# A change to a kernel

A Trainium2 kernel in Tile for eight cores. Each change is traced through the code before it is run; then its result is given, and at the end why.

## The inputs

From the reference program:

~~~python
kernel_name = 'mk_adj_resnorm_d4_adj_r2_09accc'
~~~

The reference program's inputs, by name, type and shape, before any split over the cores:

~~~text
x: bfloat16 [16, 512, 128]
adj: bfloat16 [512, 512]
L0_gnn_node_vec1: bfloat16 [512, 10]
L0_gnn_node_vec2: bfloat16 [10, 512]
L0_gnn_W: bfloat16 [896, 128]
L0_gnn_b: bfloat16 [128]
L1_gnn_W1: bfloat16 [256, 128]
L1_gnn_b1: bfloat16 [256]
L1_gnn_g1: bfloat16 [256]
L1_gnn_be1: bfloat16 [256]
L1_gnn_W2: bfloat16 [128, 256]
L1_gnn_b2: bfloat16 [128]
L1_gnn_g2: bfloat16 [128]
L1_gnn_be2: bfloat16 [128]
L2_gnn_Wg0: bfloat16 [128, 128]
L2_gnn_bg0: bfloat16 [128]
L2_gnn_Wg1: bfloat16 [128, 128]
L2_gnn_bg1: bfloat16 [128]
L2_gnn_Wih: bfloat16 [4, 512, 128]
L2_gnn_Whh: bfloat16 [4, 512, 128]
L2_gnn_bih: bfloat16 [4, 512]
L2_gnn_bhh: bfloat16 [4, 512]
L3_gnn_alpha_train: bfloat16 [512]
L3_gnn_w: bfloat16 [128, 128]
L3_gnn_d: bfloat16 [128]
L3_gnn_fc_in_w: bfloat16 [128, 128]
L3_gnn_fc_in_b: bfloat16 [128]
~~~

## The kernel

This version passes the check below. Parts that the changes do not touch are left out, as marked.

~~~python
import math
from contextlib import ExitStack
from concourse import mybir
BF = mybir.dt.bfloat16
F32 = mybir.dt.float32
I32 = mybir.dt.int32
ALU = mybir.AluOpType
ACTF = mybir.ActivationFunctionType
AX = mybir.AxisListType
def input_shard_spec():
    return {"x": (("core_a", "core_b", "hbm"), None, None)}
def kernel(tc, ins, outs):
    nc = tc.nc
    out = outs[0]
    GROUPS = [list(range(8))]
    DT = 1.0 / 8.0
    EPS = 1e-5
    S128 = math.sqrt(128.0)
    V, A, P, TE = nc.vector, nc.scalar, nc.gpsimd, nc.tensor
    mm = nc.tensor.matmul
    GATE = [2, 0, 1, 3]
    with ExitStack() as es:
        sb = es.enter_context(tc.sbuf_pool(name="sb", bufs=1))
        wk = es.enter_context(tc.sbuf_pool(name="wk", bufs=2))
        pp = es.enter_context(tc.psum_pool(name="pp", bufs=1))
        es.enter_context(tc.manual_schedule())
        cnt = [0]
        def T(shape, dt, name):
            return sb.tile(shape, dt, name=name)
        def PS(bank, shape=(128, 512), dt=F32):
            cnt[0] += 1
            return pp.tile(list(shape), dt, name="ps%d" % cnt[0], offset=2048 * bank)
        A_sb = T([128, 4, 512], BF, "A_sb")
        xr = T([128, 2, 4, 128], BF, "xr")
        nv1 = T([128, 4, 10], BF, "nv1")
        nv2 = T([10, 512], BF, "nv2")
        W0 = T([128, 7, 128], BF, "W0")
# ... lines 38 to 41 left out
        Wihn = T([128, 4, 4, 128], BF, "Wihn")
        Whhn = T([128, 3, 4, 128], BF, "Whhn")
        w3 = T([128, 128], BF, "w3")
        fc = T([128, 128], BF, "fc")
        alp = T([128, 4], BF, "alp")
        b8 = T([128, 4, 128], BF, "b8")
# ... lines 48 to 56 left out
        idn = T([128, 128], BF, "idn")
        ones = T([128, 128], BF, "ones")
        nones = T([128, 1], BF, "nones")
        E4 = T([128, 4, 512], BF, "E4")
        V.memset(idn[:], 0.0)
        onesw = T([128, 512], BF, "onesw")
        V.memset(ones[:], 1.0)
        V.memset(onesw[:], 1.0)
        V.memset(E4[:], 0.0)
        V.memset(nones[:], -1.0)
        V.memset(b8[:], 0.0)
        P.affine_select(out=idn[:], in_=idn[:], compare_op=ALU.not_equal, fill=1.0, base=0,
                        pattern=[[-1, 128]], channel_multiplier=1)
        Cm = T([128, 128], BF, "Cm")
        P.tensor_scalar(Cm[:], idn[:], -1.0 / 128.0, None, ALU.add)
        P.affine_select(out=E4[:], in_=E4[:], compare_op=ALU.not_equal, fill=1.0, base=0,
                        pattern=[[1, 4], [-1, 512]], channel_multiplier=4)
        def col(name, j, n=1):
            nc.sync.dma_start(out=cols[:, j:j + n], in_=ins[name][:].rearrange("(c p) -> p c", p=128))
# ... lines 76 to 96 left out
        bg0c, bg1c, d3c, fcbc = cols[:, 7:8], cols[:, 8:9], cols[:, 9:10], cols[:, 10:11]
        def bc(ap, n=128):
            return ap.to_broadcast([128, n])
        def rep4(ap, k=4):
            return ap.unsqueeze(1).to_broadcast([ap.shape[0], k, 128])
        def rb(ap):
            return ap.unsqueeze(2).to_broadcast([128, ap.shape[1], 128])
        def warm(bank, n, w=512):
            p = PS(bank)
            for _ in range(n):
                mm(p[:, 0:w], lhsT=ones[:], rhs=onesw[:, 0:w], start=True, stop=True)
        warm(7, 4)
        nv1T = T([10, 4, 128], BF, "nv1T")
# ... lines 110 to 112 left out
        V.tensor_copy(out=nv1T[:], in_=p[0:10])
        mx = T([128, 4], F32, "mx")
        nmx = T([128, 4], F32, "nmx")
        ssum = T([128, 4], F32, "ssum")
        zs = []
# ... lines 118 to 124 left out
        def expo(t):
            e = wk.tile([128, 512], BF, name="e")
            A.activation(e[:], zs[t][:], ACTF.Exp, bias=nmx[:, t:t + 1], accum_out=ssum[:, t:t + 1])
        AT = T([128, 4, 512], BF, "AT")
        pA = [PS(b, (128, 4, 128), BF) for b in (5, 6, 7, 0)]
        for t in range(4):
            for u in range(4):
                TE.transpose(pA[u][:, t, :], A_sb[:, t, u::4], idn[:])
        def evA(eng, u):
            eng(out=AT[:, u, :].rearrange("q (p t) -> q t p", t=4), in_=pA[u][:])
        expo(0)
# ... lines 136 to 142 left out
        xT = T([128, 2, 512], BF, "xT")
# ... lines 144 to 147 left out
        A.copy(out=xT[:, 0, :].rearrange("q (p t) -> q t p", t=4), in_=p[:, 0])
        pxT = p
        def bcast(cl, name, bank, eng):
            p = PS(bank)
            for t in range(4):
                mm(p[:], lhsT=bc(cl[:, t:t + 1]), rhs=E4[:, t, :], start=(t == 0), stop=(t == 3))
            r = T([128, 512], BF, name)
            eng(out=r[:], in_=p[:])
            return r
        wt = T([128, 5, 128], F32, "wt")
        P.tensor_add(out=wt[:, 0, :], in0=W0[:, 0, :], in1=idn[:])
        P.tensor_add(out=wt[:, 1:3, :], in0=W0[:, 1:3, :], in1=W0[:, 3:5, :])
        P.tensor_copy(out=wt[:, 3:5, :], in_=W0[:, 5:7, :])
        dj = T([128, 4, 128], BF, "dj")
        for t in range(4):
            P.tensor_mul(out=dj[:, t, :], in0=A_sb[:, t, t::4], in1=idn[:])
        wm = T([128, 5], F32, "wm")
        V.tensor_reduce(out=wm[:], in_=wt[:], op=ALU.add, axis=AX.X)
        V.tensor_scalar(wm[:], wm[:], -1.0 / 128.0, None, ALU.mult)
        Wc = T([128, 5, 128], BF, "Wc")
        P.tensor_tensor(out=Wc[:], in0=wt[:], in1=rb(wm[:]), op=ALU.add)
        AE = T([128, 4, 512], BF, "AE")
        for u in range(4):
            P.tensor_add(out=AE[:, u, :], in0=AT[:, u, :], in1=E4[:, u, :])
        rs = T([128, 4], F32, "rs")
        V.reciprocal(rs[:], ssum[:])
        a4 = T([128, 4], BF, "a4")
        V.tensor_mul(out=a4[:], in0=ssum[:], in1=rs[:])
        V.tensor_copy(out=xT[:, 1, :].rearrange("q (p t) -> q t p", t=4), in_=pxT[:, 1])
        s_bc = T([128, 512], BF, "s_bc")
# ... lines 178 to 180 left out
        A.copy(out=s_bc[:], in_=p[:])
        pd = PS(4, (128, 4))
# ... lines 183 to 188 left out
        a_bc = bcast(a4, "a_bc", 3, A.copy)
        lnd = T([128, 4], F32, "lnd")
        dinv = T([128, 4], F32, "dinv")
        dinvb = T([128, 4], BF, "dinvb")
# ... lines 193 to 195 left out
        scl = T([128, 4, 2, 512], BF, "scl")
        for b in range(2):
            V.tensor_mul(out=scl[:, 0, b], in0=xT[:, b], in1=s_bc[:])
            V.tensor_mul(out=scl[:, 1, b], in0=scl[:, 0, b], in1=s_bc[:])
            V.tensor_mul(out=scl[:, 2, b], in0=xT[:, b], in1=a_bc[:])
            V.tensor_mul(out=scl[:, 3, b], in0=scl[:, 2, b], in1=a_bc[:])
        WihT = T([128, 4, 4, 128], BF, "WihT")
        WhhT = T([128, 3, 4, 128], BF, "WhhT")
        idf = T([128, 128], F32, "idf")
        wTf = T([128, 2, 128], F32, "wTf")
        dcl = T([128, 1], F32, "dcl")
        idc = T([128, 128], F32, "idc")
        M1 = T([128, 128], F32, "M1")
        M2 = T([128, 128], F32, "M2")
        M4 = T([128, 128], F32, "M4")
        Q = T([128, 9, 128], F32, "Q")
        fcf = T([128, 128], F32, "fcf")
        fcbf = T([128, 1], F32, "fcbf")
        ImM = T([128, 128], F32, "ImM")
        S = T([128, 8, 128], F32, "S")
        Fb = T([128, 9, 128], F32, "Fb")
        G = T([128, 9, 128], BF, "G")
        bin9 = T([128, 9], F32, "bin9")
        bef = T([128, 9, 128], F32, "bef")
        bet = T([128, 9, 128], BF, "bet")
        ind = T([128, 4, 256], BF, "ind")
        icol = T([128, 4], BF, "icol")
        Dg0 = T([128, 128], BF, "Dg0")
        ale = T([128, 4], F32, "ale")
        alcb = T([128, 4], BF, "alcb")
        PT = T([128, 4, 512], BF, "PT")
        tmpP = T([128, 4, 512], BF, "tmpP")
        CB = [float(math.comb(8, a)) for a in range(9)]
        def f_tr(W, D, q, bank, eng):
            p = PS(bank, (128, 4, 128), BF)
            for s in range(4):
                TE.transpose(p[:, s, :], W[:, q, GATE[s], :], idn[:])
            eng(out=D[:, q], in_=p[:])
        def f_c0():
            P.tensor_copy(out=idf[:], in_=idn[:])
            P.tensor_scalar(idc[:], idf[:], 1.0 - DT, None, ALU.mult)
            P.tensor_scalar(Q[:, 0, :], idf[:], -1.0 / 128.0, None, ALU.add)
            P.tensor_scalar(S[:, 7, :], Q[:, 0, :], DT, None, ALU.mult)
            P.tensor_copy(out=fcf[:], in_=fc[:])
            P.tensor_scalar(dcl[:], d3c, 0.0, 1.0, ALU.max, ALU.min)
            for a in range(9):
                P.memset(bin9[:, a:a + 1], CB[a])
        def f_m1():
            p = PS(1, (128, 128), BF)
            TE.transpose(p[:], w3[:], idn[:])
            A.copy(out=wTf[:, 0, :], in_=p[:])
            A.mul(wTf[:, 1, :], p[:], dcl[:, 0:1])
        def f_m2():
            p = PS(2, (128, 128))
            mm(p[:], lhsT=wTf[:, 1, :], rhs=wTf[:, 0, :], start=True, stop=True)
            V.scalar_tensor_tensor(out=M1[:], in0=p[:], scalar=DT, in1=idc[:], op0=ALU.mult, op1=ALU.add)
            P.tensor_sub(out=ImM[:], in0=idf[:], in1=M1[:])
            P.tensor_copy(out=fcbf[:], in_=fcbc)
        def f_a():
            p = PS(3, (128, 2, 128))
            mm(p[:, 0, :], lhsT=M1[:], rhs=Q[:, 0, :], start=True, stop=True, skip_group_check=True)
            mm(p[:, 1, :], lhsT=M1[:], rhs=M1[:], start=True, stop=True, skip_group_check=True)
            A.copy(out=Q[:, 1, :], in_=p[:, 0, :])
            A.copy(out=M2[:], in_=p[:, 1, :])
        def f_b():
            p = PS(5, (128, 3, 128))
            mm(p[:, 0:2, :], lhsT=M2[:], rhs=Q[:, 0:2, :], start=True, stop=True, skip_group_check=True)
            mm(p[:, 2, :], lhsT=M2[:], rhs=M2[:], start=True, stop=True, skip_group_check=True)
            A.copy(out=Q[:, 2:4, :], in_=p[:, 0:2, :])
            A.copy(out=M4[:], in_=p[:, 2, :])
        def f_c():
            p = PS(5, (128, 4, 128))
            mm(p[:], lhsT=M4[:], rhs=Q[:, 0:4, :], start=True, stop=True)
            A.copy(out=Q[:, 4:8, :], in_=p[:])
        def f_d():
            p = PS(6, (128, 128))
            mm(p[:], lhsT=M4[:], rhs=Q[:, 4, :], start=True, stop=True)
            V.tensor_copy(out=Q[:, 8, :], in_=p[:])
        def f_S(a, bank):
            p = PS(bank, (128, 128))
            mm(p[:], lhsT=ImM[:], rhs=S[:, a, :], start=True, stop=True)
            V.scalar_tensor_tensor(out=S[:, a - 1, :], in0=Q[:, 8 - a, :], scalar=DT * CB[a], in1=p[:],
                                   op0=ALU.mult, op1=ALU.add)
            if a == 1:
                P.tensor_add(out=S[:, 0, :], in0=S[:, 0, :], in1=Q[:, 0, :])
        def f_F(i, bank, eng):
            p = PS(bank, (128, 3, 128))
            mm(p[:], lhsT=fcf[:], rhs=Q[:, 3 * i:3 * i + 3, :], start=True, stop=True)
            eng(out=Fb[:, 3 * i:3 * i + 3, :], in_=p[:])
        def f_G(a):
            if a == 8:
                P.tensor_copy(out=G[:, 8, :], in_=Fb[:, 0, :])
            else:
                P.tensor_scalar(Fb[:, 8 - a, :], Fb[:, 8 - a, :], CB[a], None, ALU.mult)
                P.tensor_add(out=G[:, a, :], in0=Fb[:, 8 - a, :], in1=S[:, a, :])
        def f_B(i, bank, eng):
            p = PS(bank, (128, 3, 128))
            mm(p[:], lhsT=bc(fcbf[:]), rhs=Q[:, 3 * i:3 * i + 3, :], start=True, stop=True)
            eng(out=bef[:, 3 * i:3 * i + 3, :], in_=p[:])
            P.tensor_tensor(out=bet[:, 3 * i:3 * i + 3, :], in0=bef[:, 3 * i:3 * i + 3, :],
                            in1=rb(bin9[:, 3 * i:3 * i + 3]), op=ALU.mult)
        def f_al():
            A.activation(ale[:], alp[:], ACTF.Exp, scale=-1.0)
            V.tensor_scalar(ale[:], ale[:], 1.0, None, ALU.add)
            V.reciprocal(ale[:], ale[:])
            V.tensor_scalar(alcb[:], ale[:], 0.5 * DT, None, ALU.mult)
        def f_ind():
            P.tensor_add(out=icol[:], in0=idn[:, 0:4], in1=idn[:, 4:8])
            for s in range(4):
                P.tensor_copy(out=ind[:, s, :], in_=bc(icol[:, GATE[s]:GATE[s] + 1], 256))
            P.tensor_mul(out=Dg0[:], in0=idn[:], in1=bc(bg0c))
        def f_PT(u):
            P.tensor_sub(out=tmpP[:, u, :], in0=AT[:, u, :], in1=E4[:, u, :])
            P.tensor_mul(out=PT[:, u, :], in0=tmpP[:, u, :], in1=al_bc[:])
        x1 = T([128, 2, 4, 128], BF, "x1")
        x1d = T([128, 2, 4, 128], BF, "x1d")
        pl0 = [PS(5, (128, 4, 128)), PS(6, (128, 4, 128))]
        for b in range(2):
            mm(pl0[b][:], lhsT=bc(b0c), rhs=rep4(Cm[:]), start=True, stop=False, skip_group_check=True)
        def l0mm(b, ks):
            for k in ks:
                for t in range(4):
                    src = xT[:, b, t::4] if k == 0 else scl[:, k - 1, b, t::4]
                    mm(pl0[b][:, t, :], lhsT=src, rhs=Wc[:, k, :], start=False, stop=(t == 3 and k == 4),
                       skip_group_check=True)
# ... lines 321 to 323 left out
        di_bc = bcast(dinvb, "di_bc", 7, A.copy)
        AH = T([128, 4, 512], BF, "AH")
        for u in range(4):
            P.tensor_mul(out=AH[:, u, :], in0=AE[:, u, :], in1=di_bc[:])
        l0mm(0, (3, 4))
        l0mm(1, (1, 2, 3, 4))
# ... lines 330 to 334 left out
        f_c0()
        def sumsq(p, n, eng, name):
            if eng is A:
                ss = T([128, n], F32, "ss" + name)
                for t in range(n):
                    j2 = wk.tile([128, 128], BF, name="j2a")
                    A.activation(j2[:], p[:, t, :], ACTF.Square, accum_out=ss[:, t:t + 1])
                return ss[:], 1.0 / 128.0
            st = T([128, n, 6], F32, "st" + name)
            mv = T([128, n, 2], F32, "mv" + name)
            for t in range(n):
                V.bn_stats(out=st[:, t, :], in_=p[:, t, :])
            for t in range(n):
                V.bn_aggr(out=mv[:, t, :], in_=st[:, t, :])
            return mv[:, :, 1], 1.0
        def rstd_act(r, ss, scale, n, name):
            l = wk.tile([128, n], F32, name="ln" + name)
            A.activation(l[:], ss, ACTF.Ln, scale=scale, bias=EPS)
            A.activation(r, l[:], ACTF.Exp, scale=-0.5)
        r0 = [T([128, 4], F32, "rl0_%d" % b) for b in range(2)]
# ... lines 355 to 360 left out
        A.copy(out=W12T[:], in_=pW12[:])
        f_m1()
        f_m2()
        f_a()
        warm(1, 3)
# ... lines 366 to 369 left out
        agT = T([128, 2, 512], BF, "agT")
        pag = [PS(7), PS(0)]
        for b in range(2):
            for u in range(4):
                mm(pag[b][:], lhsT=x1d[:, b, u, :], rhs=AH[:, u, :], start=(u == 0), stop=(u == 3))
            A.copy(out=agT[:, b, :], in_=pag[b][:])
        h1p = {}
        st1 = T([128, 2, 2, 6], F32, "st1")
        for b in range(2):
            for c in range(2):
                p = PS(1 + 2 * b + c)
# ... lines 381 to 383 left out
        for c in range(2):
            V.bn_aggr(out=snd1[:, c, 1:3], in_=st1[:, c, :, :])
        for b in range(2):
            for t in range(4):
                A.mul(x1[:, b, t, :], pl0[b][:, t, :], r0[b][:, t:t + 1])
        def send(snd, n, name):
            rcv = T([128, 8, n, 3], F32, name)
            with tc.collective(replica_groups=GROUPS, shared_outs=[rcv[:]], sems=1) as cc:
                inc = cc.remote_dma_broadcast_einops(rcv[:].rearrange("p r c k -> p r (c k)"),
                                                     snd[:].rearrange("p c k -> p (c k)"),
                                                     remote_sem=cc.sems[0], repeat="R p f -> S p R f")
                cc.wait_inc(cc.sems[0], inc, acquire=[rcv[:]])
            return rcv
        def bn_scale(rcv, n, gam, bet, name):
            mv = T([128, n, 2], F32, name + "mv")
            for c in range(n):
                V.bn_aggr(out=mv[:, c, :], in_=rcv[:, :, c, :])
            rstd = T([128, n], F32, name + "r")
            l = T([128, n], F32, name + "l")
            A.activation(l[:], mv[:, :, 1], ACTF.Ln, bias=EPS)
            A.activation(rstd[:], l[:], ACTF.Exp, scale=-0.5)
            sc = T([128, n], F32, name + "sc")
            nsc = T([128, n], F32, name + "nsc")
            sh = T([128, n], F32, name + "sh")
            V.scalar_tensor_tensor(out=nsc[:], in0=rstd[:], scalar=-1.0, in1=gam, op0=ALU.mult, op1=ALU.mult)
            V.tensor_mul(out=sc[:], in0=rstd[:], in1=gam)
            for c in range(n):
                V.scalar_tensor_tensor(out=sh[:, c:c + 1], in0=mv[:, c, 0:1], scalar=nsc[:, c:c + 1],
                                       in1=bet[:, c:c + 1], op0=ALU.mult, op1=ALU.add)
            return sc, sh
        rcv1 = send(snd1, 2, "rcv1")
        f_S(7, 0)
        f_b()
        f_tr(Wihn, WihT, 0, 6, A.copy)
        f_tr(Wihn, WihT, 1, 7, A.copy)
        f_c()
        warm(0, 2)
# ... lines 421 to 435 left out
        V.bn_aggr(out=snd2[:, 0, 1:3], in_=st2[:])
        rcv2 = send(snd2, 1, "rcv2")
        px2 = [PS(1, (128, 4, 128)), PS(2, (128, 4, 128))]
        for b in range(2):
            mm(px2[b][:], lhsT=idn[:], rhs=x1[:, b], start=True, stop=False, skip_group_check=True)
        f_ind()
        f_d()
        f_F(0, 3, V.tensor_copy)
        f_F(1, 4, V.tensor_copy)
        f_F(2, 5, V.tensor_copy)
        sc2, sh2 = bn_scale(rcv2, 1, g2c, be2c, "e2")
        SC = T([128, 128], BF, "SC")
        DC = T([128, 128], BF, "DC")
        V.tensor_scalar(SC[:], Cm[:], sc2[:, 0:1], None, ALU.mult)
        V.tensor_scalar(DC[:], Cm[:], sh2[:, 0:1], None, ALU.mult)
        f_al()
        for b in range(2):
            f_tr(Wihn, WihT, 2 + b, 6 + b, V.tensor_copy)
        warm(0, 2)
# ... lines 455 to 460 left out
        ssx = [sumsq(px2[0], 4, A, "x2"), sumsq(px2[1], 4, V, "x2")]
# ... lines 462 to 464 left out
        hT = T([128, 2, 512], BF, "hT")
# ... lines 466 to 468 left out
        pa = [PS(0), PS(3)]
# ... lines 470 to 473 left out
        f_S(6, 5)
        f_S(5, 6)
        pb = [PS(4), PS(7)]
# ... lines 477 to 480 left out
        al_bc = bcast(alcb, "al_bc", 5, V.tensor_copy)
        f_S(4, 6)
        pc = [PS(1, (128, 4, 128)), PS(2, (128, 4, 128))]
# ... lines 484 to 488 left out
        f_S(3, 5)
        for q in range(3):
            f_tr(Whhn, WhhT, q, 6, V.tensor_copy)
        A.preload_act_table_set("sigmoid_and_others")
        pe = [PS(0), PS(3)]
# ... lines 494 to 500 left out
        f_S(2, 5)
        f_S(1, 6)
        for u in range(4):
            f_PT(u)
        for a in range(8, -1, -1):
            f_G(a)
        HB = T([128, 2, 512], BF, "HB")
# ... lines 508 to 517 left out
        NU = len(units[0])
        def pre(b, i):
            if i >= NU:
                return
            u = units[b][i]
            n, q, k = u["n"], u["q"], u["k"]
            if n == 128:
                g = PS(2 * b + i % 2, (128, 4, 128))
            else:
                g = PS(2 * (2 * b + i % 2), (128, 4, 256))
            u["g"] = g
            if n == 128:
                mm(g[:], lhsT=b8[:, q, :], rhs=ind[:, :, 0:n], start=True, stop=False, skip_group_check=True)
            else:
                mm(g[:, 0:2, 0:n], lhsT=b8[:, q, :], rhs=ind[:, 0:2, 0:n], start=True, stop=False,
                   skip_group_check=True)
                s = 3 if k == 0 else 2
                mm(g[:, s:4, 0:n], lhsT=b8[:, q, :], rhs=ind[:, s:4, 0:n], start=True, stop=False,
                   skip_group_check=True)
            if k > 0:
                for j in range(4):
                    mm(g[:, j, 0:n], lhsT=WihT[:, q, j, :], rhs=u["x"], start=False, stop=False, skip_group_check=True)
        def rec(b, i):
            u = units[b][i]
            g, n, q, k = u["g"], u["n"], u["q"], u["k"]
            for j in ((0, 1, 2, 3) if k else (0, 1, 3)):
                if k:
                    mm(g[:, j, 0:n], lhsT=WhhT[:, q - 1, j, :], rhs=units[b][i - 1]["h"], start=False,
                       stop=True, skip_group_check=True)
                else:
                    mm(g[:, j, 0:n], lhsT=WihT[:, q, j, :], rhs=u["x"], start=False, stop=True, skip_group_check=True)
        def gates(b, i):
            u = units[b][i]
            g, n, k = u["g"], u["n"], u["k"]
            gt = wk.tile([128, 256], BF, name="gt%d" % b)
            sg = wk.tile([128, 3, 256], BF, name="sg%d" % b)
            u["sg"] = sg
            A.activation(gt[:, 0:n], g[:, 0, 0:n], ACTF.Tanh)
            e = 3 if k else 2
            A.activation(sg[:, 0:e - 1, 0:n], g[:, 1:e, 0:n], ACTF.Sigmoid)
            c = wk.tile([128, 256], BF, name="c%d" % b)
            u["c"] = c
            if k:
                fcv = wk.tile([128, 256], BF, name="fc%d" % b)
                V.tensor_mul(out=c[:, 0:n], in0=sg[:, 0, 0:n], in1=gt[:, 0:n])
                V.tensor_mul(out=fcv[:, 0:n], in0=sg[:, 1, 0:n], in1=units[b][i - 1]["c"][:, 0:n])
                V.tensor_add(out=c[:, 0:n], in0=c[:, 0:n], in1=fcv[:, 0:n])
            else:
                V.tensor_mul(out=c[:, 0:n], in0=sg[:, 0, 0:n], in1=gt[:, 0:n])
        def outp(b, i):
            u = units[b][i]
            g, n = u["g"], u["n"]
            sg = u["sg"]
            A.activation(sg[:, 2, 0:n], g[:, 3, 0:n], ACTF.Sigmoid)
            tcn = wk.tile([128, 256], BF, name="tc%d" % b)
            A.activation(tcn[:, 0:n], u["c"][:, 0:n], ACTF.Tanh)
            if u["last"]:
                V.tensor_mul(out=u["dst"], in0=sg[:, 2, 0:n], in1=tcn[:, 0:n])
            else:
                h = wk.tile([128, 256], BF, name="h%d" % b)
                V.tensor_mul(out=h[:, 0:n], in0=sg[:, 2, 0:n], in1=tcn[:, 0:n])
                u["h"] = h[:, 0:n]
        x3 = T([128, 2, 4, 128], BF, "x3")
        x3T = T([128, 2, 4, 128], BF, "x3T")
        mh = T([128, 8], F32, "mh")
        P.memset(mh[:], -0.5)
        st3 = T([128, 2, 4, 6], F32, "st3")
        mv3 = T([128, 2, 4, 2], F32, "mv3")
        ve3 = T([128, 2, 4], F32, "ve3")
        r3 = T([128, 2, 4], F32, "r3")
        p3 = {}
        def l_mm(b, ts, bank):
            p3[b, ts] = PS(bank, (128, len(ts), 128))
            for i, t in enumerate(ts):
                p = p3[b, ts][:, i, :]
                mm(p, lhsT=idn[:], rhs=x2[:, b, t, :], start=(i == 0), stop=False, skip_group_check=True)
                mm(p, lhsT=HB[:, b, t::4], rhs=Cm[:], start=False, stop=(i == len(ts) - 1), skip_group_check=True)
        def l_st(b, ts, t):
            V.bn_stats(out=st3[:, b, t, :], in_=p3[b, ts][:, t - ts[0], :])
        def l_ag(b, t):
            V.bn_aggr(out=mv3[:, b, t, :], in_=st3[:, b, t, :])
        def l_no(b, ts, t):
            V.tensor_scalar(x3[:, b, t, :], p3[b, ts][:, t - ts[0], :], r3[:, b, t:t + 1], None, ALU.mult)
        def l_tr(b, ts, bank, eng):
            p = PS(bank, (128, len(ts), 128), BF)
            for i, t in enumerate(ts):
                TE.transpose(p[:, i, :], x3[:, b, t, :], idn[:])
            eng(out=x3T[:, b, ts[0]:ts[-1] + 1, :], in_=p[:])
        T012, T3 = (0, 1, 2), (3,)
        pre(0, 0)
        pre(1, 0)
        for i in range(NU):
# ... lines 610 to 615 left out
            if i == 7:
                l_mm(0, T012, 4)
                l_mm(1, T012, 5)
            if i == 8:
                l_st(1, T012, 0)
                l_st(1, T012, 1)
            if i == 10:
                l_no(0, T012, 2)
                l_no(1, T012, 0)
                l_no(1, T012, 1)
            outp(0, i)
            outp(1, i)
            if i == 7:
                for t in T012:
                    l_st(0, T012, t)
                f_B(0, 6, V.tensor_copy)
            if i == 8:
                l_st(1, T012, 2)
                for b in range(2):
                    for t in T012:
                        l_ag(b, t)
                P.tensor_scalar(ve3[:, :, 0:3], mv3[:, :, 0:3, 1], EPS, None, ALU.add)
                P.tensor_tensor(out=r3[:, :, 0:3], in0=ve3[:, :, 0:3], in1=mh[:, 0:6].rearrange("p (b t) -> p b t", b=2),
                                op=ALU.pow)
                f_B(1, 7, V.tensor_copy)
            if i == 9:
                f_B(2, 6, V.tensor_copy)
                l_no(0, T012, 0)
                l_no(0, T012, 1)
        A.preload_act_table_set("natural_log_exp_and_others")
        l_mm(0, T3, 0)
        l_mm(1, T3, 1)
# ... lines 648 to 651 left out
        l_no(1, T012, 2)
        l_tr(0, T012, 6, V.tensor_copy)
# ... lines 654 to 657 left out
        l_tr(0, T3, 7, A.copy)
        l_tr(1, T012, 6, A.copy)
# ... lines 660 to 663 left out
        for b in range(2):
            Zp = None
            for a in range(8, -1, -1):
                base = 4 * b + 2 * (a % 2)
                ps = [PS(base + h, (128, 2, 128)) for h in range(2)]
                def tl(t):
                    return ps[t // 2][:, t % 2, :]
# ... lines 671 to 680 left out
                Z = wk.tile([128, 4, 128], BF if a > 0 else F32, name="Z%d" % (a > 0))
# ... lines 682 to 686 left out
            for t in range(4):
                j2 = wk.tile([128, 128], BF, name="j3%d" % (t % 2))
# ... lines 689 to 708 left out
~~~

## The check

Each version is built for the chip and then run in the instruction-level simulator with its race detector on. The run must end, and the outputs must be finite and agree with the reference within bounds. A version can fail by a data race, a semaphore race, a deadlock, NaN or inf, wrong values, a read of memory that it has not written, or a refusal by the build. The simulator fills memory that was never written with NaN and refuses most reads of bytes that still belong to an earlier tile. Tile gives a tile its slot at its first write; tiles of one tag take their slots in the order in which the code first writes them, while other ready work may be reordered; a deadlock over slots is found when the kernel is built.

## Change 1, to the kernel above

~~~diff
--- before.py
+++ after.py
@@ -58,10 +58,10 @@
         ones = T([128, 128], BF, "ones")
         nones = T([128, 1], BF, "nones")
         E4 = T([128, 4, 512], BF, "E4")
+        onesw = T([128, 512], BF, "onesw")
         V.memset(idn[:], 0.0)
-        onesw = T([128, 512], BF, "onesw")
+        V.memset(onesw[:], 1.0)
         V.memset(ones[:], 1.0)
-        V.memset(onesw[:], 1.0)
         V.memset(E4[:], 0.0)
         V.memset(nones[:], -1.0)
         V.memset(b8[:], 0.0)
@@ -101,104 +101,6 @@
             return ap.unsqueeze(1).to_broadcast([ap.shape[0], k, 128])
         def rb(ap):
             return ap.unsqueeze(2).to_broadcast([128, ap.shape[1], 128])
-        def warm(bank, n, w=512):
-            p = PS(bank)
-            for _ in range(n):
-                mm(p[:, 0:w], lhsT=ones[:], rhs=onesw[:, 0:w], start=True, stop=True)
-        warm(7, 4)
-        nv1T = T([10, 4, 128], BF, "nv1T")
-        p = PS(0, (128, 4, 128), BF)
-        for t in range(4):
-            TE.transpose(p[0:10, t, :], nv1[:, t, :], idn[:])
-        V.tensor_copy(out=nv1T[:], in_=p[0:10])
-        mx = T([128, 4], F32, "mx")
-        nmx = T([128, 4], F32, "nmx")
-        ssum = T([128, 4], F32, "ssum")
-        zs = []
-        for t in range(4):
-            p = PS(1 + t)
-            mm(p[:], lhsT=nv1T[:, t, :], rhs=nv2[:], start=True, stop=True)
-            z = T([128, 512], F32, "z%d" % t)
-            V.tensor_scalar(z[:], p[:], 0.0, 0.0, ALU.max, ALU.max, accum_out=mx[:, t:t + 1])
-            V.tensor_scalar(nmx[:, t:t + 1], mx[:, t:t + 1], -1.0, None, ALU.mult)
-            zs.append(z)
-        def expo(t):
-            e = wk.tile([128, 512], BF, name="e")
-            A.activation(e[:], zs[t][:], ACTF.Exp, bias=nmx[:, t:t + 1], accum_out=ssum[:, t:t + 1])
-        AT = T([128, 4, 512], BF, "AT")
-        pA = [PS(b, (128, 4, 128), BF) for b in (5, 6, 7, 0)]
-        for t in range(4):
-            for u in range(4):
-                TE.transpose(pA[u][:, t, :], A_sb[:, t, u::4], idn[:])
-        def evA(eng, u):
-            eng(out=AT[:, u, :].rearrange("q (p t) -> q t p", t=4), in_=pA[u][:])
-        expo(0)
-        expo(1)
-        evA(A.copy, 0)
-        expo(2)
-        evA(A.copy, 1)
-        expo(3)
-        evA(V.tensor_copy, 2)
-        evA(V.tensor_copy, 3)
-        xT = T([128, 2, 512], BF, "xT")
-        p = PS(1, (128, 2, 4, 128), BF)
-        for b in range(2):
-            for t in range(4):
-                TE.transpose(p[:, b, t, :], xr[:, b, t, :], idn[:])
-        A.copy(out=xT[:, 0, :].rearrange("q (p t) -> q t p", t=4), in_=p[:, 0])
-        pxT = p
-        def bcast(cl, name, bank, eng):
-            p = PS(bank)
-            for t in range(4):
-                mm(p[:], lhsT=bc(cl[:, t:t + 1]), rhs=E4[:, t, :], start=(t == 0), stop=(t == 3))
-            r = T([128, 512], BF, name)
-            eng(out=r[:], in_=p[:])
-            return r
-        wt = T([128, 5, 128], F32, "wt")
-        P.tensor_add(out=wt[:, 0, :], in0=W0[:, 0, :], in1=idn[:])
-        P.tensor_add(out=wt[:, 1:3, :], in0=W0[:, 1:3, :], in1=W0[:, 3:5, :])
-        P.tensor_copy(out=wt[:, 3:5, :], in_=W0[:, 5:7, :])
-        dj = T([128, 4, 128], BF, "dj")
-        for t in range(4):
-            P.tensor_mul(out=dj[:, t, :], in0=A_sb[:, t, t::4], in1=idn[:])
-        wm = T([128, 5], F32, "wm")
-        V.tensor_reduce(out=wm[:], in_=wt[:], op=ALU.add, axis=AX.X)
-        V.tensor_scalar(wm[:], wm[:], -1.0 / 128.0, None, ALU.mult)
-        Wc = T([128, 5, 128], BF, "Wc")
-        P.tensor_tensor(out=Wc[:], in0=wt[:], in1=rb(wm[:]), op=ALU.add)
-        AE = T([128, 4, 512], BF, "AE")
-        for u in range(4):
-            P.tensor_add(out=AE[:, u, :], in0=AT[:, u, :], in1=E4[:, u, :])
-        rs = T([128, 4], F32, "rs")
-        V.reciprocal(rs[:], ssum[:])
-        a4 = T([128, 4], BF, "a4")
-        V.tensor_mul(out=a4[:], in0=ssum[:], in1=rs[:])
-        V.tensor_copy(out=xT[:, 1, :].rearrange("q (p t) -> q t p", t=4), in_=pxT[:, 1])
-        s_bc = T([128, 512], BF, "s_bc")
-        p = PS(2)
-        for u in range(4):
-            mm(p[:], lhsT=ones[:], rhs=AT[:, u, :], start=(u == 0), stop=(u == 3))
-        A.copy(out=s_bc[:], in_=p[:])
-        pd = PS(4, (128, 4))
-        for t in range(4):
-            for u in range(4):
-                mm(pd[:, t:t + 1], lhsT=AT[:, u, t::4], rhs=ones[:, 0:1], start=(u == 0), stop=False)
-            for u in range(4):
-                mm(pd[:, t:t + 1], lhsT=A_sb[:, u, t::4], rhs=ones[:, 0:1], start=False, stop=False)
-            mm(pd[:, t:t + 1], lhsT=dj[:, t, :], rhs=nones[:], start=False, stop=True)
-        a_bc = bcast(a4, "a_bc", 3, A.copy)
-        lnd = T([128, 4], F32, "lnd")
-        dinv = T([128, 4], F32, "dinv")
-        dinvb = T([128, 4], BF, "dinvb")
-        A.activation(lnd[:], pd[:], ACTF.Ln, bias=1.0)
-        A.activation(dinvb[:], lnd[:], ACTF.Exp, scale=-0.5)
-        A.activation(dinv[:], lnd[:], ACTF.Exp, scale=-0.5)
-        scl = T([128, 4, 2, 512], BF, "scl")
-        for b in range(2):
-            V.tensor_mul(out=scl[:, 0, b], in0=xT[:, b], in1=s_bc[:])
-            V.tensor_mul(out=scl[:, 1, b], in0=scl[:, 0, b], in1=s_bc[:])
-            V.tensor_mul(out=scl[:, 2, b], in0=xT[:, b], in1=a_bc[:])
-            V.tensor_mul(out=scl[:, 3, b], in0=scl[:, 2, b], in1=a_bc[:])
         WihT = T([128, 4, 4, 128], BF, "WihT")
         WhhT = T([128, 3, 4, 128], BF, "WhhT")
         idf = T([128, 128], F32, "idf")
@@ -236,21 +138,12 @@
             P.tensor_scalar(idc[:], idf[:], 1.0 - DT, None, ALU.mult)
             P.tensor_scalar(Q[:, 0, :], idf[:], -1.0 / 128.0, None, ALU.add)
             P.tensor_scalar(S[:, 7, :], Q[:, 0, :], DT, None, ALU.mult)
-            P.tensor_copy(out=fcf[:], in_=fc[:])
-            P.tensor_scalar(dcl[:], d3c, 0.0, 1.0, ALU.max, ALU.min)
             for a in range(9):
                 P.memset(bin9[:, a:a + 1], CB[a])
-        def f_m1():
-            p = PS(1, (128, 128), BF)
-            TE.transpose(p[:], w3[:], idn[:])
-            A.copy(out=wTf[:, 0, :], in_=p[:])
-            A.mul(wTf[:, 1, :], p[:], dcl[:, 0:1])
         def f_m2():
             p = PS(2, (128, 128))
             mm(p[:], lhsT=wTf[:, 1, :], rhs=wTf[:, 0, :], start=True, stop=True)
             V.scalar_tensor_tensor(out=M1[:], in0=p[:], scalar=DT, in1=idc[:], op0=ALU.mult, op1=ALU.add)
-            P.tensor_sub(out=ImM[:], in0=idf[:], in1=M1[:])
-            P.tensor_copy(out=fcbf[:], in_=fcbc)
         def f_a():
             p = PS(3, (128, 2, 128))
             mm(p[:, 0, :], lhsT=M1[:], rhs=Q[:, 0, :], start=True, stop=True, skip_group_check=True)
@@ -258,13 +151,13 @@
             A.copy(out=Q[:, 1, :], in_=p[:, 0, :])
             A.copy(out=M2[:], in_=p[:, 1, :])
         def f_b():
-            p = PS(5, (128, 3, 128))
+            p = PS(0, (128, 3, 128))
             mm(p[:, 0:2, :], lhsT=M2[:], rhs=Q[:, 0:2, :], start=True, stop=True, skip_group_check=True)
             mm(p[:, 2, :], lhsT=M2[:], rhs=M2[:], start=True, stop=True, skip_group_check=True)
             A.copy(out=Q[:, 2:4, :], in_=p[:, 0:2, :])
             A.copy(out=M4[:], in_=p[:, 2, :])
         def f_c():
-            p = PS(5, (128, 4, 128))
+            p = PS(1, (128, 4, 128))
             mm(p[:], lhsT=M4[:], rhs=Q[:, 0:4, :], start=True, stop=True)
             A.copy(out=Q[:, 4:8, :], in_=p[:])
         def f_d():
@@ -307,6 +200,113 @@
         def f_PT(u):
             P.tensor_sub(out=tmpP[:, u, :], in0=AT[:, u, :], in1=E4[:, u, :])
             P.tensor_mul(out=PT[:, u, :], in0=tmpP[:, u, :], in1=al_bc[:])
+        def warm(bank, n, w=512):
+            p = PS(bank)
+            for _ in range(n):
+                mm(p[:, 0:w], lhsT=onesw[:, 0:128], rhs=onesw[:, 0:w], start=True, stop=True)
+        f_c0()
+        warm(7, 5, 384)
+        nv1T = T([10, 4, 128], BF, "nv1T")
+        p = PS(0, (128, 4, 128), BF)
+        for t in range(4):
+            TE.transpose(p[0:10, t, :], nv1[:, t, :], idn[:])
+        V.tensor_copy(out=nv1T[:], in_=p[0:10])
+        warm(7, 3, 256)
+        mx = T([128, 4], F32, "mx")
+        nmx = T([128, 4], F32, "nmx")
+        ssum = T([128, 4], F32, "ssum")
+        zs = []
+        for t in range(4):
+            p = PS(1 + t)
+            mm(p[:], lhsT=nv1T[:, t, :], rhs=nv2[:], start=True, stop=True)
+            z = T([128, 512], F32, "z%d" % t)
+            V.tensor_scalar(z[:], p[:], 0.0, 0.0, ALU.max, ALU.max, accum_out=mx[:, t:t + 1])
+            V.tensor_scalar(nmx[:, t:t + 1], mx[:, t:t + 1], -1.0, None, ALU.mult)
+            zs.append(z)
+        def expo(t):
+            e = wk.tile([128, 512], BF, name="e")
+            A.activation(e[:], zs[t][:], ACTF.Exp, bias=nmx[:, t:t + 1], accum_out=ssum[:, t:t + 1])
+        AT = T([128, 4, 512], BF, "AT")
+        pA = [PS(b, (128, 4, 128), BF) for b in (5, 6, 7, 0)]
+        for t in range(4):
+            for u in range(4):
+                TE.transpose(pA[u][:, t, :], A_sb[:, t, u::4], idn[:])
+        def evA(eng, u):
+            eng(out=AT[:, u, :].rearrange("q (p t) -> q t p", t=4), in_=pA[u][:])
+        expo(0)
+        expo(1)
+        evA(A.copy, 0)
+        expo(2)
+        evA(A.copy, 1)
+        expo(3)
+        evA(V.tensor_copy, 2)
+        evA(V.tensor_copy, 3)
+        xT = T([128, 2, 512], BF, "xT")
+        p = PS(1, (128, 2, 4, 128), BF)
+        for b in range(2):
+            for t in range(4):
+                TE.transpose(p[:, b, t, :], xr[:, b, t, :], idn[:])
+        A.copy(out=xT[:, 0, :].rearrange("q (p t) -> q t p", t=4), in_=p[:, 0])
+        pxT = p
+        def bcast(cl, name, bank, eng):
+            p = PS(bank)
+            for t in range(4):
+                mm(p[:], lhsT=bc(cl[:, t:t + 1]), rhs=E4[:, t, :], start=(t == 0), stop=(t == 3))
+            r = T([128, 512], BF, name)
+            eng(out=r[:], in_=p[:])
+            return r
+        wt = T([128, 5, 128], F32, "wt")
+        P.tensor_add(out=wt[:, 0, :], in0=W0[:, 0, :], in1=idn[:])
+        P.tensor_add(out=wt[:, 1:3, :], in0=W0[:, 1:3, :], in1=W0[:, 3:5, :])
+        P.tensor_copy(out=wt[:, 3:5, :], in_=W0[:, 5:7, :])
+        dj = T([128, 4, 128], BF, "dj")
+        for t in range(4):
+            P.tensor_mul(out=dj[:, t, :], in0=A_sb[:, t, t::4], in1=idn[:])
+        P.tensor_scalar(dcl[:], d3c, 0.0, 1.0, ALU.max, ALU.min)
+        wm = T([128, 5], F32, "wm")
+        V.tensor_reduce(out=wm[:], in_=wt[:], op=ALU.add, axis=AX.X)
+        V.tensor_scalar(wm[:], wm[:], -1.0 / 128.0, None, ALU.mult)
+        Wc = T([128, 5, 128], BF, "Wc")
+        P.tensor_tensor(out=Wc[:], in0=wt[:], in1=rb(wm[:]), op=ALU.add)
+        AE = T([128, 4, 512], BF, "AE")
+        for u in range(2):
+            P.tensor_add(out=AE[:, u, :], in0=AT[:, u, :], in1=E4[:, u, :])
+        rs = T([128, 4], F32, "rs")
+        V.reciprocal(rs[:], ssum[:])
+        a4 = T([128, 4], BF, "a4")
+        V.tensor_mul(out=a4[:], in0=ssum[:], in1=rs[:])
+        V.tensor_copy(out=xT[:, 1, :].rearrange("q (p t) -> q t p", t=4), in_=pxT[:, 1])
+        s_bc = T([128, 512], BF, "s_bc")
+        p = PS(2)
+        for u in range(4):
+            mm(p[:], lhsT=ones[:], rhs=AT[:, u, :], start=(u == 0), stop=(u == 3))
+        A.copy(out=s_bc[:], in_=p[:])
+        a_bc = bcast(a4, "a_bc", 3, A.copy)
+        pd = PS(4, (128, 4))
+        for t in range(4):
+            for u in range(4):
+                mm(pd[:, t:t + 1], lhsT=AT[:, u, t::4], rhs=ones[:, 0:1], start=(u == 0), stop=False)
+            for u in range(4):
+                mm(pd[:, t:t + 1], lhsT=A_sb[:, u, t::4], rhs=ones[:, 0:1], start=False, stop=False)
+            mm(pd[:, t:t + 1], lhsT=dj[:, t, :], rhs=nones[:], start=False, stop=True)
+        p_m1 = PS(1, (128, 128), BF)
+        TE.transpose(p_m1[:], w3[:], idn[:])
+        lnd = T([128, 4], F32, "lnd")
+        dinv = T([128, 4], F32, "dinv")
+        dinvb = T([128, 4], BF, "dinvb")
+        A.activation(lnd[:], pd[:], ACTF.Ln, bias=1.0)
+        A.activation(dinvb[:], lnd[:], ACTF.Exp, scale=-0.5)
+        A.activation(dinv[:], lnd[:], ACTF.Exp, scale=-0.5)
+        A.copy(out=wTf[:, 0, :], in_=p_m1[:])
+        A.mul(wTf[:, 1, :], p_m1[:], dcl[:, 0:1])
+        scl = T([128, 4, 2, 512], BF, "scl")
+        for b in range(2):
+            V.tensor_mul(out=scl[:, 0, b], in0=xT[:, b], in1=s_bc[:])
+            V.tensor_mul(out=scl[:, 1, b], in0=scl[:, 0, b], in1=s_bc[:])
+            if b == 0:
+                V.tensor_add(out=AE[:, 2:4, :], in0=AT[:, 2:4, :], in1=E4[:, 2:4, :])
+            V.tensor_mul(out=scl[:, 2, b], in0=xT[:, b], in1=a_bc[:])
+            V.tensor_mul(out=scl[:, 3, b], in0=scl[:, 2, b], in1=a_bc[:])
         x1 = T([128, 2, 4, 128], BF, "x1")
         x1d = T([128, 2, 4, 128], BF, "x1d")
         pl0 = [PS(5, (128, 4, 128)), PS(6, (128, 4, 128))]
@@ -323,16 +323,21 @@
         l0mm(0, (1, 2))
         di_bc = bcast(dinvb, "di_bc", 7, A.copy)
         AH = T([128, 4, 512], BF, "AH")
-        for u in range(4):
+        for u in range(2):
             P.tensor_mul(out=AH[:, u, :], in0=AE[:, u, :], in1=di_bc[:])
+        V.tensor_mul(out=AH[:, 2:4, :], in0=AE[:, 2:4, :], in1=di_bc[:].unsqueeze(1).to_broadcast([128, 2, 512]))
         l0mm(0, (3, 4))
+        f_m2()
+        P.tensor_sub(out=ImM[:], in0=idf[:], in1=M1[:])
+        P.tensor_copy(out=fcf[:], in_=fc[:])
+        P.tensor_copy(out=fcbf[:], in_=fcbc)
+        f_ind()
         l0mm(1, (1, 2, 3, 4))
         W12T = T([128, 4, 128], BF, "W12T")
         p = PS(0, (128, 4, 128), BF)
         for j, s in enumerate([W1n[:, 0, :], W1n[:, 1, :], W2n[:, 0:128], W2n[:, 128:256]]):
             TE.transpose(p[:, j, :], s, idn[:])
         pW12 = p
-        f_c0()
         def sumsq(p, n, eng, name):
             if eng is A:
                 ss = T([128, n], F32, "ss" + name)
@@ -359,33 +364,36 @@
             V.tensor_mul(out=rd0[b][:], in0=r0[b][:], in1=dinv[:])
             V.tensor_tensor(out=x1d[:, b], in0=pl0[b][:], in1=rb(rd0[b][:]), op=ALU.mult)
         A.copy(out=W12T[:], in_=pW12[:])
-        f_m1()
-        f_m2()
         f_a()
-        warm(1, 3)
+        warm(1, 5)
         snd1 = T([128, 2, 3], F32, "snd1")
         snd2 = T([128, 1, 3], F32, "snd2")
         P.memset(snd1[:], 1.0)
         P.memset(snd2[:], 1.0)
         agT = T([128, 2, 512], BF, "agT")
         pag = [PS(7), PS(0)]
-        for b in range(2):
-            for u in range(4):
-                mm(pag[b][:], lhsT=x1d[:, b, u, :], rhs=AH[:, u, :], start=(u == 0), stop=(u == 3))
-            A.copy(out=agT[:, b, :], in_=pag[b][:])
         h1p = {}
         st1 = T([128, 2, 2, 6], F32, "st1")
-        for b in range(2):
+        def agg1(b, us):
+            for u in us:
+                mm(pag[b][:], lhsT=x1d[:, b, u, :], rhs=AH[:, u, :], start=(u == 0), stop=(u == 3))
+        def w1mm(b):
             for c in range(2):
-                p = PS(1 + 2 * b + c)
+                p = PS(3 + 2 * b + c)
                 mm(p[:], lhsT=W12T[:, c, :], rhs=agT[:, b, :], start=True, stop=True)
                 V.bn_stats(out=st1[:, c, b, :], in_=p[:])
                 h1p[b, c] = p
+        for b in range(2):
+            V.tensor_tensor(out=x1[:, b], in0=pl0[b][:], in1=rb(r0[b][:]), op=ALU.mult)
+        agg1(0, range(4))
+        A.copy(out=agT[:, 0, :], in_=pag[0][:])
+        agg1(1, range(3))
+        w1mm(0)
+        agg1(1, (3,))
+        A.copy(out=agT[:, 1, :], in_=pag[1][:])
+        w1mm(1)
         for c in range(2):
             V.bn_aggr(out=snd1[:, c, 1:3], in_=st1[:, c, :, :])
-        for b in range(2):
-            for t in range(4):
-                A.mul(x1[:, b, t, :], pl0[b][:, t, :], r0[b][:, t:t + 1])
         def send(snd, n, name):
             rcv = T([128, 8, n, 3], F32, name)
             with tc.collective(replica_groups=GROUPS, shared_outs=[rcv[:]], sems=1) as cc:
@@ -412,12 +420,10 @@
                                        in1=bet[:, c:c + 1], op0=ALU.mult, op1=ALU.add)
             return sc, sh
         rcv1 = send(snd1, 2, "rcv1")
-        f_S(7, 0)
+        f_tr(Wihn, WihT, 0, 1, A.copy)
+        f_tr(Wihn, WihT, 1, 2, A.copy)
         f_b()
-        f_tr(Wihn, WihT, 0, 6, A.copy)
-        f_tr(Wihn, WihT, 1, 7, A.copy)
-        f_c()
-        warm(0, 2)
+        warm(1, 4)
         sc1, sh1 = bn_scale(rcv1, 2, g1c, be1c, "e1")
         oT = T([128, 2, 512], BF, "oT")
         st2 = T([128, 2, 6], F32, "st2")
@@ -435,62 +441,51 @@
             A.copy(out=oT[:, b, :], in_=po[b][:])
         V.bn_aggr(out=snd2[:, 0, 1:3], in_=st2[:])
         rcv2 = send(snd2, 1, "rcv2")
-        px2 = [PS(1, (128, 4, 128)), PS(2, (128, 4, 128))]
+        f_c()
+        px2 = [PS(3, (128, 4, 128)), PS(4, (128, 4, 128))]
         for b in range(2):
             mm(px2[b][:], lhsT=idn[:], rhs=x1[:, b], start=True, stop=False, skip_group_check=True)
-        f_ind()
-        f_d()
-        f_F(0, 3, V.tensor_copy)
-        f_F(1, 4, V.tensor_copy)
-        f_F(2, 5, V.tensor_copy)
+        f_tr(Whhn, WhhT, 0, 5, A.copy)
+        warm(6, 4)
         sc2, sh2 = bn_scale(rcv2, 1, g2c, be2c, "e2")
         SC = T([128, 128], BF, "SC")
         DC = T([128, 128], BF, "DC")
         V.tensor_scalar(SC[:], Cm[:], sc2[:, 0:1], None, ALU.mult)
         V.tensor_scalar(DC[:], Cm[:], sh2[:, 0:1], None, ALU.mult)
-        f_al()
-        for b in range(2):
-            f_tr(Wihn, WihT, 2 + b, 6 + b, V.tensor_copy)
-        warm(0, 2)
         x2 = T([128, 2, 4, 128], BF, "x2")
         for b in range(2):
             for t in range(4):
                 mm(px2[b][:, t, :], lhsT=oT[:, b, t::4], rhs=SC[:], start=False, stop=False, skip_group_check=True)
             mm(px2[b][:], lhsT=ones[:], rhs=rep4(DC[:]), start=False, stop=True, skip_group_check=True)
         rx = [T([128, 4], F32, "rx2_%d" % b) for b in range(2)]
+        warm(6, 4)
         ssx = [sumsq(px2[0], 4, A, "x2"), sumsq(px2[1], 4, V, "x2")]
         for b in range(2):
             rstd_act(rx[b][:], *ssx[b], 4, "x2%d" % b)
             V.tensor_tensor(out=x2[:, b], in0=px2[b][:], in1=rb(rx[b][:]), op=ALU.mult)
+        f_al()
         hT = T([128, 2, 512], BF, "hT")
         ag = T([128, 2, 512], BF, "ag")
         h1 = T([128, 2, 512], BF, "h1")
         gr = T([128, 2, 4, 128], BF, "gr")
-        pa = [PS(0), PS(3)]
+        pa = [PS(0), PS(1)]
         for b in range(2):
             for u in range(4):
                 mm(pa[b][:], lhsT=x2[:, b, u, :], rhs=AT[:, u, :], start=(u == 0), stop=(u == 3))
             (A.copy if b == 0 else V.tensor_copy)(out=ag[:, b, :], in_=pa[b][:])
-        f_S(6, 5)
-        f_S(5, 6)
-        pb = [PS(4), PS(7)]
+        pb = [PS(2), PS(5)]
         for b in range(2):
             mm(pb[b][:], lhsT=Dg0[:], rhs=s_bc[:], start=True, stop=False)
             mm(pb[b][:], lhsT=Wg0[:], rhs=ag[:, b, :], start=False, stop=True)
             A.activation(h1[:, b, :], pb[b][:], ACTF.Relu)
-        al_bc = bcast(alcb, "al_bc", 5, V.tensor_copy)
-        f_S(4, 6)
-        pc = [PS(1, (128, 4, 128)), PS(2, (128, 4, 128))]
+        pc = [PS(3, (128, 4, 128)), PS(4, (128, 4, 128))]
         for b in range(2):
             mm(pc[b][:], lhsT=bc(bg1c), rhs=rep4(idn[:]), start=True, stop=False, skip_group_check=True)
             for t in range(4):
                 mm(pc[b][:, t, :], lhsT=h1[:, b, t::4], rhs=Wg1[:], start=False, stop=(t == 3), skip_group_check=True)
             (A.copy if b == 0 else V.tensor_copy)(out=gr[:, b], in_=pc[b][:])
-        f_S(3, 5)
-        for q in range(3):
-            f_tr(Whhn, WhhT, q, 6, V.tensor_copy)
         A.preload_act_table_set("sigmoid_and_others")
-        pe = [PS(0), PS(3)]
+        pe = [PS(0), PS(1)]
         for b in range(2):
             for u in range(4):
                 mm(pe[b][:], lhsT=gr[:, b, u, :], rhs=AT[:, u, :], start=(u == 0), stop=(u == 3))
@@ -498,12 +493,6 @@
                 A.activation(hT[:, b, :], pe[b][:], ACTF.Relu)
             else:
                 V.tensor_scalar(hT[:, b, :], pe[b][:], 0.0, None, ALU.max)
-        f_S(2, 5)
-        f_S(1, 6)
-        for u in range(4):
-            f_PT(u)
-        for a in range(8, -1, -1):
-            f_G(a)
         HB = T([128, 2, 512], BF, "HB")
         units = []
         for b in range(2):
@@ -521,19 +510,11 @@
                 return
             u = units[b][i]
             n, q, k = u["n"], u["q"], u["k"]
-            if n == 128:
-                g = PS(2 * b + i % 2, (128, 4, 128))
-            else:
-                g = PS(2 * (2 * b + i % 2), (128, 4, 256))
+            g = PS(2 * ((2 * i + b) % 3), (128, 4, 256))
             u["g"] = g
-            if n == 128:
-                mm(g[:], lhsT=b8[:, q, :], rhs=ind[:, :, 0:n], start=True, stop=False, skip_group_check=True)
-            else:
-                mm(g[:, 0:2, 0:n], lhsT=b8[:, q, :], rhs=ind[:, 0:2, 0:n], start=True, stop=False,
-                   skip_group_check=True)
-                s = 3 if k == 0 else 2
-                mm(g[:, s:4, 0:n], lhsT=b8[:, q, :], rhs=ind[:, s:4, 0:n], start=True, stop=False,
-                   skip_group_check=True)
+            mm(g[:, 0:2, 0:n], lhsT=b8[:, q, :], rhs=ind[:, 0:2, 0:n], start=True, stop=False, skip_group_check=True)
+            s = 3 if k == 0 else 2
+            mm(g[:, s:4, 0:n], lhsT=b8[:, q, :], rhs=ind[:, s:4, 0:n], start=True, stop=False, skip_group_check=True)
             if k > 0:
                 for j in range(4):
                     mm(g[:, j, 0:n], lhsT=WihT[:, q, j, :], rhs=u["x"], start=False, stop=False, skip_group_check=True)
@@ -604,8 +585,73 @@
                 TE.transpose(p[:, i, :], x3[:, b, t, :], idn[:])
             eng(out=x3T[:, b, ts[0]:ts[-1] + 1, :], in_=p[:])
         T012, T3 = (0, 1, 2), (3,)
+        VC = V.tensor_copy
+        def fl(i, pos):
+            if pos == 0:
+                if i == 0:
+                    f_tr(Wihn, WihT, 2, 6, VC)
+                elif i == 1:
+                    f_tr(Whhn, WhhT, 1, 6, VC)
+                elif i == 2:
+                    f_d()
+                    f_F(0, 7, VC)
+                elif i == 3:
+                    f_S(5, 7)
+                elif i == 4:
+                    f_S(3, 7)
+                elif i == 5:
+                    f_S(1, 7)
+                elif i == 6:
+                    f_B(1, 6, VC)
+                elif i == 7:
+                    l_mm(0, T012, 6)
+                    l_mm(1, T012, 7)
+                elif i == 8:
+                    l_st(1, T012, 0)
+                    l_st(1, T012, 1)
+                elif i == 10:
+                    l_no(0, T012, 2)
+                    l_no(1, T012, 0)
+            else:
+                if i == 0:
+                    f_tr(Wihn, WihT, 3, 7, VC)
+                    f_S(7, 6)
+                elif i == 1:
+                    f_tr(Whhn, WhhT, 2, 7, VC)
+                    f_S(6, 6)
+                elif i == 2:
+                    f_F(1, 6, VC)
+                elif i == 3:
+                    f_S(4, 6)
+                    f_F(2, 7, VC)
+                elif i == 4:
+                    f_S(2, 6)
+                    f_B(0, 7, VC)
+                    for a in range(8, 0, -1):
+                        f_G(a)
+                elif i == 5:
+                    f_G(0)
+                elif i == 6:
+                    f_B(2, 7, VC)
+                elif i == 7:
+                    for t in T012:
+                        l_st(0, T012, t)
+                elif i == 8:
+                    l_st(1, T012, 2)
+                    for b in range(2):
+                        for t in T012:
+                            l_ag(b, t)
+                    P.tensor_scalar(ve3[:, :, 0:3], mv3[:, :, 0:3, 1], EPS, None, ALU.add)
+                    P.tensor_tensor(out=r3[:, :, 0:3], in0=ve3[:, :, 0:3],
+                                    in1=mh[:, 0:6].rearrange("p (b t) -> p b t", b=2), op=ALU.pow)
+                elif i == 9:
+                    l_no(0, T012, 0)
+                    l_no(0, T012, 1)
         pre(0, 0)
         pre(1, 0)
+        al_bc = bcast(alcb, "al_bc", 6, VC)
+        for u in range(4):
+            f_PT(u)
         for i in range(NU):
             rec(0, i)
             gates(0, i)
@@ -613,50 +659,27 @@
             gates(1, i)
             pre(0, i + 1)
             pre(1, i + 1)
-            if i == 7:
-                l_mm(0, T012, 4)
-                l_mm(1, T012, 5)
-            if i == 8:
-                l_st(1, T012, 0)
-                l_st(1, T012, 1)
-            if i == 10:
-                l_no(0, T012, 2)
-                l_no(1, T012, 0)
-                l_no(1, T012, 1)
+            fl(i, 0)
             outp(0, i)
             outp(1, i)
-            if i == 7:
-                for t in T012:
-                    l_st(0, T012, t)
-                f_B(0, 6, V.tensor_copy)
-            if i == 8:
-                l_st(1, T012, 2)
-                for b in range(2):
-                    for t in T012:
-                        l_ag(b, t)
-                P.tensor_scalar(ve3[:, :, 0:3], mv3[:, :, 0:3, 1], EPS, None, ALU.add)
-                P.tensor_tensor(out=r3[:, :, 0:3], in0=ve3[:, :, 0:3], in1=mh[:, 0:6].rearrange("p (b t) -> p b t", b=2),
-                                op=ALU.pow)
-                f_B(1, 7, V.tensor_copy)
-            if i == 9:
-                f_B(2, 6, V.tensor_copy)
-                l_no(0, T012, 0)
-                l_no(0, T012, 1)
+            fl(i, 1)
         A.preload_act_table_set("natural_log_exp_and_others")
-        l_mm(0, T3, 0)
-        l_mm(1, T3, 1)
+        l_tr(0, T012, 6, VC)
+        l_mm(0, T3, 2)
+        l_mm(1, T3, 3)
+        warm(5, 2)
         l_st(0, T3, 3)
         l_st(1, T3, 3)
         l_ag(0, 3)
         l_ag(1, 3)
+        l_no(1, T012, 1)
         l_no(1, T012, 2)
-        l_tr(0, T012, 6, V.tensor_copy)
         A.activation(ve3[:, :, 3], mv3[:, :, 3, 1], ACTF.Ln, bias=EPS)
         A.activation(r3[:, :, 3], ve3[:, :, 3], ACTF.Exp, scale=-0.5)
         l_no(0, T3, 3)
         l_no(1, T3, 3)
-        l_tr(0, T3, 7, A.copy)
-        l_tr(1, T012, 6, A.copy)
+        l_tr(1, T012, 7, A.copy)
+        l_tr(0, T3, 6, A.copy)
         l_tr(1, T3, 7, A.copy)
         fin = T([128, 2, 4, 128], BF, "fin")
         every = T([128, 8, 2, 4, 128], BF, "every")
~~~

### Trace

1. Hunks in order.
 (a) The memset of `onesw` moves earlier.
 (b) The prologue moves below the `f_*` definitions. `warm` takes `onesw[:, 0:128]` as lhsT; `f_c0()` runs first and loses `fcf` and `dcl`. `f_m1` is inlined as `p_m1` (bank 1), `f_m2` loses `ImM` and `fcbf`, and `AE` splits P/V.
 (c) `f_b` goes to bank 0, `f_c` to bank 1.
 (d) `AH` splits P/V; `f_m2`, `ImM`, `fcf`, `fcbf` and `f_ind` follow `l0mm(0, (3, 4))`.
 (e) `agg1` and `w1mm` interleave; h1p takes banks 3 to 6; `x1` is made by V.
 (f) Fillers around the two collectives change; px2 is 3, 4; pa 0, 1; pb 2, 5; pc 3, 4; pe 0, 1.
 (g) `g = PS(2 * ((2 * i + b) % 3), (128, 4, 256))`.
 (h) `fl(i, pos)` spreads the weight work over the loop, on banks 6 and 7.
 (i) The tail changes banks and order.

2. Hunks a and b, first writers. `warm` reads only `onesw`, which has its memset before. `f_c0` reads `idn`, finished by the affine_select, and writes idf, idc, Q[0], S[7] and bin9; all of those tiles and `CB` are created above the call. `dcl` is written by P after the `dj` loop, before `A.mul(wTf[:, 1, :], p_m1[:], dcl[:, 0:1])`. `fcf`, `fcbf` and `ImM` are written before `f_F`, `f_B` and `f_S` use them. Closed.

3. Bank 1 in the prologue: z for t=0, then the xT transposes, then `p_m1`. Does `p_m1` overwrite `pxT[:, 1]` before V copies it? That V copy is traced before the transpose, so the old tile has its last reader ahead of the new writer. Bank 2: z, s_bc, then `f_m2`; A.copy of s_bc precedes. Bank 3: a_bc's A.copy precedes `f_a`. No stale access is found here.

4. Split `AE` and `AH`. P writes u=0,1; V writes `AE[:, 2:4, :]` at b==0 in the scl loop; `AH[:, 2:4, :]` reads that and `di_bc` broadcast to [128, 2, 512]. Shapes agree, all operands are SBUF, and `AT` is complete. The four slices are covered once each.

5. h1p banks 3+2b+c: 3, 4, 5, 6. Banks 5, 6 hold `pl0`. Its last readers are x1d and the V `x1` op, both traced before `w1mm(1)`. `f_a` in bank 3 has been copied out by A. pag[1] (bank 0) has u=0..2, then `w1mm(0)` starts in banks 3, 4, then u=3. The Trainium skill's PSUM page says `first_mm` clears bits only in its own 2 KiB bank, so the partial sum in bank 0 survives. st1 for b=0 and b=1 is written before `bn_aggr`.

6. Across the first collective: the f_tr calls use banks 1, 2, `f_b` 0, `warm` 1. None touches 3 to 6, where h1p waits for rcv1. The lines assigning `po` are left out; nothing printed shows a clash with banks 5 and 6, and this stays unresolved. `f_c` (bank 1) reads M4 and Q[0:4], all made by `f_c0`, `f_a` and `f_b`. px2 at 3, 4 is read by the x2 op before pc reuses those banks. pb at 2, 5 follows f_tr tiles already copied out.

7. `f_al` now runs after x2 and before `al_bc`. `al_bc` (bank 6) is formed after pre(1, 0) and before `f_PT`, its only printed reader.

8. Rotation of g, the largest change. i=0: b=0 banks 0,1; b=1 banks 2,3. pre(0,1): index 2, banks 4,5. pre(1,1): index 3 mod 3 = 0, banks 0,1 again, while `outp(0, 0)`, which reads `g[:, 3, 0:n]` in bank 1, is traced later. In general 2(i+1)+1 is 2i mod 3, so every trip does this; i=5 gives indices 10 and 13, both 1 mod 3. Is that a read of overwritten data, or a cycle?

9. Each PS is a separate tile, and Tile makes a tile's release depend on all its accessors, the later `outp` read included. The first matmul of pre(1, i+1) therefore waits for ACT's sigmoid in outp(0, i). That sigmoid needs rec(0, i) and sits behind gates(1, i), which needs rec(1, i); both are ahead on the tensor queue. Between gates(1, i) and that sigmoid no printed ACT instruction depends on pre(1, i+1) or on `fl(i, 0)`, whose copies are on V. So the wait runs one way: no cycle with in-order engine queues.

10. Would the builder take a tile whose predecessor is read later in the code? The passing version shows it. Its 256-wide tiles must come before the 128-wide ones, because l_mm at i=7 takes banks 4, 5. If the last wide unit is even, pre(0, next) takes bank 1 inside g(0, last) = banks 0,1. If it is odd, pre(1, next) takes bank 2 inside g(0, last) = banks 2,3. In both cases outp(0, last) is traced afterwards, so the same overlap already builds and runs there.

11. g at n=128 in a two-bank tile: j=0,1 in the first bank, 2,3 in the second. The two start matmuls hit separate banks, and for k=0 `s = 3` leaves j=2 unwritten; rec skips it and gates reads only j=0 and `1:2`. Closed.

12. Weights inside the loop. WihT[0], [1] and WhhT[0] exist before it. fl(0) adds WihT[2], [3]; pre(b, 2) comes at i=1. fl(1) adds WhhT[1], [2]; rec(b, 2) comes after. If q follows the unit index in the first chain, every read has its writer. The unit definitions are left out.

13. Polynomial chain: f_d (Q[8]) at i=2 precedes f_F(2) at i=3. f_S 7, 6, 5, 4, 3, 2 run at i=0, 1, 3, 3, 4, 4; Q[1] to Q[6] exist. f_G(8..1) follows f_S(2), which gives S[1]; f_S(1) at i=5 precedes f_G(0). f_F covers 0:9. f_B 0, 1, 2 occur at i=4, 6, 6, before l_mm takes banks 6, 7 at i=7. Nothing is lost.

14. Tail: l_tr(0, T012, 6) follows the last reader of p3[0], at i=10. l_no(1) for t=0, 1, 2 is at i=10 and twice after the loop, before l_tr(1, T012, 7). T3 uses banks 2, 3 and `warm` 5, after the last g reads. x3 is complete for both b.

15. Weighing: every printed new access has an ordered writer. The riskiest is pre(1, i+1) over the banks of g(0, i), closed by the release on outp's sigmoid `A.activation(sg[:, 2, 0:n], g[:, 3, 0:n], ACTF.Sigmoid)`. What remains is the unseen `po` banks and unit table. The forecast is a pass.

Verdict before the run: it passes the check (chance of passing: 80 in 100).

### Result

The version passed the check.

## Why change 1 passed

A near version deadlocked:

~~~text
concourse.bass_interp.DeadlockException: Deadlock detected!
Tile ps65_896 (needed by I-897, InstMatmult from kernel.py::165) is waiting for a slot of tag 'offset=4096 bytes=2048 bufs=1 align_bytes=32' of pool 'pp' (bufs=1); live tiles on the bytes of that tag's free slots: ps64_889.
If tiles on the same bytes must be live at the same time, give one of them other bytes, for example with offset= or a larger ring window.
Core 0, ins I-898, InstTensorCopy from kernel.py::166 deadlocked waiting for instruction I-897, InstMatmult from kernel.py::165 to complete in instruction I-898
[cut]
~~~

From that version to this one:

~~~diff
--- before.py
+++ after.py
@@ -162,5 +162,5 @@
             A.copy(out=Q[:, 4:8, :], in_=p[:])
         def f_d():
-            p = PS(2, (128, 128))
+            p = PS(6, (128, 128))
             mm(p[:], lhsT=M4[:], rhs=Q[:, 4, :], start=True, stop=True)
             V.tensor_copy(out=Q[:, 8, :], in_=p[:])
@@ -595,5 +595,5 @@
                 elif i == 2:
                     f_d()
-                    f_F(0, 6, VC)
+                    f_F(0, 7, VC)
                 elif i == 3:
                     f_S(5, 7)
@@ -621,5 +621,5 @@
                     f_S(6, 6)
                 elif i == 2:
-                    f_F(1, 7, VC)
+                    f_F(1, 6, VC)
                 elif i == 3:
                     f_S(4, 6)
~~~

The place most easily broken is a filler's PSUM bank inside the LSTM loop. `g = PS(2 * ((2 * i + b) % 3), (128, 4, 256))` keeps two-bank tiles live in banks 0 to 5, and each tile stays live until its `outp`. Fillers in `fl` run between, and none may take a bank whose g tile still waits for matmuls queued behind the filler; this version keeps them in banks 6 and 7, as `p = PS(6, (128, 128))` in `f_d` does.

The near version put `f_d` in bank 2, and the message's `offset=4096` is 2048 * 2. By the code, `fl(2, 0)` follows pre(1, 3), whose index 7 mod 3 = 1 gives banks 2 and 3. `PS` numbers its tiles in call order and no other call stands between pre(1, 3) and `f_d`, so the live ps64_889, one number before ps65, is g(1, 3). Its release needs rec(1, 3) and outp(1, 3). The matmuls of rec(1, 3) stand behind `f_d`'s own matmul on the in-order tensor queue, and that matmul waits for the slot, so the wait closes a cycle. The rule (a tile waits for live tiles on its bytes) comes from the message, the order from the code.

pre(1, i+1) also waits, for g(0, i), but only for the sigmoid in outp(0, i). That sigmoid's matmuls are already queued ahead, so the wait runs one way.

On a chip. No chip run of this version is shown, and a pass in the simulator leaves that open.

The trace in hindsight. Step 9 decided it for the g tiles: pre(1, i+1) waits on an ACT read that needs no later matmul. Steps 8 and 13 recount correctly, including index 13 mod 3 = 1 and `f_S` at 0, 1, 3, 3, 4, 4; only the "every trip" of step 8 leaves out the last trip, where pre(1, i+1) returns at once. The trace never set the fillers' banks 6 and 7 against the rotation's banks 0 to 5, the point on which the near version failed; step 13 checked data order and, of the banks, only that `l_mm` takes 6 and 7 after `f_B`. Step 6 left the `po` banks open, and steps 10 and 12 relied on inferences about the unit table, whose lines are left out. The pass settles those doubts for the simulator.

To carry over. When work is moved into a loop that holds PSUM tiles across trips, list the banks live at each call. Where `tc.manual_schedule()` fixes the tensor queue's order, a filler matmul must not need a bank whose live tile can be released only by matmuls queued behind it.
